# Difference steps of the recurrence: state difference formed before the transpose, warm states kept untransposed

A Trainium2 kernel in raw Bass, reviewed for correctness before it was run.

## The reference

~~~python
import numpy as np
import jax
import jax.numpy as jnp
def _softmax(x, axis=-1):
    return jax.nn.softmax(x, axis=axis)
def _gelu(x):
    return jax.nn.gelu(x, approximate=True)
def _silu(x):
    return jax.nn.silu(x)
def _sigmoid(x):
    return jax.nn.sigmoid(x)
def _layernorm(x, axis=-1, eps=1e-05):
    m = jnp.mean(x, axis=axis, keepdims=True)
    v = jnp.var(x, axis=axis, keepdims=True)
    return (x - m) / jnp.sqrt(v + eps)
def _scatter_add(tgt, idx, src, axis=0):
    return tgt.at[idx].add(src)
def _segment_sum(src, seg, n):
    return jax.ops.segment_sum(src, seg, n)
kernel_name = 'mk_adaln_ffn_d1_seqx_r2_6d2b80'
def setup_inputs(seed: int=0):
    np.random.seed(seed)
    _w = jnp.asarray
    def _rec_inputs():
        import jax
        import jax.numpy as jnp
        _rk = jax.random.key(seed)
        x = -1.394e-06 + 0.9999 * jax.random.normal(jax.random.fold_in(_rk, 1), (4, 1024, 1024), jnp.float32)
        _lenS = 1024 - jax.random.randint(jax.random.fold_in(_rk, 7), (4,), 0, max(1, 1024 // 4) + 1, jnp.int32)
        _lenS2 = 1024 - jax.random.randint(jax.random.fold_in(_rk, 8), (4,), 0, max(1, 1024 // 4) + 1, jnp.int32)
        cond_2048 = -0.00499425 + 1.0058 * jax.random.normal(jax.random.fold_in(_rk, 11), (4, 1024), jnp.float32)
        return (x, cond_2048)
    x, cond_2048 = _rec_inputs()
    def _L0_cond_setup():
        import jax, jax.numpy as jnp
        import numpy as np
        B, T, D = (16, 128, 1024)
        key = jax.random.key(seed)
        k0, k1, k2, k3 = jax.random.split(key, 4)
        scale = 1.0 / np.sqrt(D)
        return {'initial_state': jax.random.normal(k0, (B, D), jnp.float32), 'inputs': jax.random.normal(k1, (B, T, D), jnp.float32), 'W_ih': jax.random.normal(k2, (D, 3 * D), jnp.float32) * scale, 'W_hh': jax.random.normal(k3, (D, 3 * D), jnp.float32) * scale, 'b_ih': jnp.zeros((3 * D,), jnp.float32), 'b_hh': jnp.zeros((3 * D,), jnp.float32)}
    _L0_cond_all = _L0_cond_setup()
    _L0_cond_in = {k: v for k, v in _L0_cond_all.items() if k in ('W_ih', 'W_hh', 'b_ih', 'b_hh')}
    del _L0_cond_all
    def _L0_ffn_setup():
        import jax, jax.numpy as jnp
        import numpy as np
        D_MODEL = 1024
        NUM_TILES = 64
        D_SLICE = D_MODEL // NUM_TILES
        TILES_PER_CLUSTER = 8
        NUM_CLUSTERS = NUM_TILES // TILES_PER_CLUSTER
        GRID = 16
        LN_EPS = 1e-05
        DIMS = (np.arange(NUM_TILES)[:, None] * D_SLICE + np.arange(D_SLICE)[None, :]) % D_MODEL
        DIMS = jnp.asarray(DIMS, dtype=jnp.int32)
        def _forward(x, ln_gamma, ln_beta, spline_bases, spline_slopes, output_scale):
            B, S, D = x.shape
            N = B * S
            mu = jnp.mean(x, axis=-1, keepdims=True)
            var = jnp.mean(jnp.square(x - mu), axis=-1, keepdims=True)
            xn = (x - mu) * jax.lax.rsqrt(var + LN_EPS) * ln_gamma + ln_beta
            xf = xn.reshape(N, D)
            slope_sign = jnp.sign(jnp.mean(spline_slopes, axis=-1))
            tile_sigs = jnp.zeros((NUM_TILES, D), dtype=x.dtype)
            tile_sigs = tile_sigs.at[jnp.arange(NUM_TILES)[:, None], DIMS].set(slope_sign)
            cluster_sigs = jnp.sign(tile_sigs.reshape(NUM_CLUSTERS, TILES_PER_CLUSTER, D).mean(axis=1))
            cluster_assign = jnp.arange(NUM_TILES, dtype=jnp.int32) // TILES_PER_CLUSTER
            input_sigs = jnp.sign(xf)
            cluster_scores = input_sigs @ cluster_sigs.T
            best_cluster = jnp.argmax(cluster_scores, axis=-1)
            tile_scores = input_sigs @ tile_sigs.T
            in_cluster = cluster_assign[None, :] == best_cluster[:, None]
            tile_idx = jnp.argmax(jnp.where(in_cluster, tile_scores, -jnp.inf), axis=-1)
            tok_dims = DIMS[tile_idx]
            x_slice = jnp.take_along_axis(xf, tok_dims, axis=1)
            tok_min = x_slice.min(axis=1)
            tok_max = x_slice.max(axis=1)
            onehot = tile_idx[None, :] == jnp.arange(NUM_TILES)[:, None]
            tile_min = jnp.where(onehot, tok_min[None, :], jnp.inf).min(axis=1)
            tile_max = jnp.where(onehot, tok_max[None, :], -jnp.inf).max(axis=1)
            mn = tile_min[tile_idx][:, None]
            mx = tile_max[tile_idx][:, None]
            u = jnp.clip((x_slice - mn) / (mx - mn + 1e-08), 0.0, 1.0 - 1e-06)
            gi = jnp.clip((u * GRID).astype(jnp.int32), 0, GRID - 1)
            j = jnp.arange(D_SLICE)[None, :]
            b = spline_bases[tile_idx[:, None], j, gi]
            s = spline_slopes[tile_idx[:, None], j, gi]
            x_local = (u - gi.astype(u.dtype) / GRID) * GRID
            delta = (b + s * x_local) * output_scale[tile_idx][:, None]
            out = jnp.zeros_like(xf).at[jnp.arange(N)[:, None], tok_dims].set(delta)
            return x + out.reshape(B, S, D)
        key = jax.random.key(seed)
        k1, k2, k3, k4, k5, k6 = jax.random.split(key, 6)
        x = jax.random.normal(k1, (4, 2048, D_MODEL), dtype=jnp.float32)
        ln_gamma = 1.0 + 0.1 * jax.random.normal(k2, (D_MODEL,), dtype=jnp.float32)
        ln_beta = 0.1 * jax.random.normal(k3, (D_MODEL,), dtype=jnp.float32)
        spline_bases = 0.1 * jax.random.normal(k4, (NUM_TILES, D_SLICE, GRID), dtype=jnp.float32)
        spline_slopes = 0.1 + 0.1 * jax.random.normal(k5, (NUM_TILES, D_SLICE, GRID), dtype=jnp.float32)
        output_scale = 1.0 + 0.1 * jax.random.normal(k6, (NUM_TILES,), dtype=jnp.float32)
        return {'x': x, 'ln_gamma': ln_gamma, 'ln_beta': ln_beta, 'spline_bases': spline_bases, 'spline_slopes': spline_slopes, 'output_scale': output_scale}
    _L0_ffn_all = _L0_ffn_setup()
    _L0_ffn_in = {k: v for k, v in _L0_ffn_all.items() if k in ('ln_gamma', 'ln_beta', 'spline_bases', 'spline_slopes', 'output_scale')}
    del _L0_ffn_all
    return {'x': x, 'cond_2048': cond_2048, 'L0_cond_W_ih': _L0_cond_in['W_ih'], 'L0_cond_W_hh': _L0_cond_in['W_hh'], 'L0_cond_b_ih': _L0_cond_in['b_ih'], 'L0_cond_b_hh': _L0_cond_in['b_hh'], 'L0_ffn_ln_gamma': _L0_ffn_in['ln_gamma'], 'L0_ffn_ln_beta': _L0_ffn_in['ln_beta'], 'L0_ffn_spline_bases': _L0_ffn_in['spline_bases'], 'L0_ffn_spline_slopes': _L0_ffn_in['spline_slopes'], 'L0_ffn_output_scale': _L0_ffn_in['output_scale']}
def reference(x, cond_2048, L0_cond_W_ih, L0_cond_W_hh, L0_cond_b_ih, L0_cond_b_hh, L0_ffn_ln_gamma, L0_ffn_ln_beta, L0_ffn_spline_bases, L0_ffn_spline_slopes, L0_ffn_output_scale):
    import jax
    import jax.numpy as jnp
    def _L0_cond_ref(initial_state, inputs, W_ih, W_hh, b_ih, b_hh):
        import jax, jax.numpy as jnp
        import numpy as np
        B, T, D = (16, 128, 1024)
        def cell(h, x):
            gi = x @ W_ih + b_ih
            gh = h @ W_hh + b_hh
            i_r, i_z, i_n = jnp.split(gi, 3, axis=-1)
            h_r, h_z, h_n = jnp.split(gh, 3, axis=-1)
            r = jax.nn.sigmoid(i_r + h_r)
            z = jax.nn.sigmoid(i_z + h_z)
            n = jnp.tanh(i_n + r * h_n)
            h_new = (1.0 - z) * n + z * h
            return (h_new, h_new)
        xs = jnp.swapaxes(inputs, 0, 1)
        _, hs = jax.lax.scan(cell, initial_state, xs)
        return jnp.swapaxes(hs, 0, 1)
    def _L0_ffn_ref(x, ln_gamma, ln_beta, spline_bases, spline_slopes, output_scale):
        import jax, jax.numpy as jnp
        import numpy as np
        D_MODEL = 1024
        NUM_TILES = 64
        D_SLICE = D_MODEL // NUM_TILES
        TILES_PER_CLUSTER = 8
        NUM_CLUSTERS = NUM_TILES // TILES_PER_CLUSTER
        GRID = 16
        LN_EPS = 1e-05
        DIMS = (np.arange(NUM_TILES)[:, None] * D_SLICE + np.arange(D_SLICE)[None, :]) % D_MODEL
        DIMS = jnp.asarray(DIMS, dtype=jnp.int32)
        def _forward(x, ln_gamma, ln_beta, spline_bases, spline_slopes, output_scale):
            B, S, D = x.shape
            N = B * S
            mu = jnp.mean(x, axis=-1, keepdims=True)
            var = jnp.mean(jnp.square(x - mu), axis=-1, keepdims=True)
            xn = (x - mu) * jax.lax.rsqrt(var + LN_EPS) * ln_gamma + ln_beta
            xf = xn.reshape(N, D)
            slope_sign = jnp.sign(jnp.mean(spline_slopes, axis=-1))
            tile_sigs = jnp.zeros((NUM_TILES, D), dtype=x.dtype)
            tile_sigs = tile_sigs.at[jnp.arange(NUM_TILES)[:, None], DIMS].set(slope_sign)
            cluster_sigs = jnp.sign(tile_sigs.reshape(NUM_CLUSTERS, TILES_PER_CLUSTER, D).mean(axis=1))
            cluster_assign = jnp.arange(NUM_TILES, dtype=jnp.int32) // TILES_PER_CLUSTER
            input_sigs = jnp.sign(xf)
            cluster_scores = input_sigs @ cluster_sigs.T
            best_cluster = jnp.argmax(cluster_scores, axis=-1)
            tile_scores = input_sigs @ tile_sigs.T
            in_cluster = cluster_assign[None, :] == best_cluster[:, None]
            tile_idx = jnp.argmax(jnp.where(in_cluster, tile_scores, -jnp.inf), axis=-1)
            tok_dims = DIMS[tile_idx]
            x_slice = jnp.take_along_axis(xf, tok_dims, axis=1)
            tok_min = x_slice.min(axis=1)
            tok_max = x_slice.max(axis=1)
            onehot = tile_idx[None, :] == jnp.arange(NUM_TILES)[:, None]
            tile_min = jnp.where(onehot, tok_min[None, :], jnp.inf).min(axis=1)
            tile_max = jnp.where(onehot, tok_max[None, :], -jnp.inf).max(axis=1)
            mn = tile_min[tile_idx][:, None]
            mx = tile_max[tile_idx][:, None]
            u = jnp.clip((x_slice - mn) / (mx - mn + 1e-08), 0.0, 1.0 - 1e-06)
            gi = jnp.clip((u * GRID).astype(jnp.int32), 0, GRID - 1)
            j = jnp.arange(D_SLICE)[None, :]
            b = spline_bases[tile_idx[:, None], j, gi]
            s = spline_slopes[tile_idx[:, None], j, gi]
            x_local = (u - gi.astype(u.dtype) / GRID) * GRID
            delta = (b + s * x_local) * output_scale[tile_idx][:, None]
            out = jnp.zeros_like(xf).at[jnp.arange(N)[:, None], tok_dims].set(delta)
            return x + out.reshape(B, S, D)
        return _forward(x, ln_gamma, ln_beta, spline_bases, spline_slopes, output_scale)
    x = x + _L0_ffn_ref(_L0_cond_ref(cond_2048, x, L0_cond_W_ih, L0_cond_W_hh, L0_cond_b_ih, L0_cond_b_hh), L0_ffn_ln_gamma, L0_ffn_ln_beta, L0_ffn_spline_bases, L0_ffn_spline_slopes, L0_ffn_output_scale)
    return x
_drawn_inputs = setup_inputs
def setup_inputs(seed=0):
    import zlib
    import numpy as np
    out = dict(_drawn_inputs(seed))
    spreads = {'L0_cond_b_ih': (0.0, 0.1), 'L0_cond_b_hh': (0.0, 0.1)}
    factors = {'L0_ffn_ln_gamma': 5.184,
     'L0_ffn_ln_beta': 4.385,
     'L0_ffn_spline_bases': 4.708,
     'L0_ffn_spline_slopes': 8.0,
     'L0_ffn_output_scale': 8.0}
    for name, (base, spread) in spreads.items():
        noise = np.random.default_rng([zlib.crc32(name.encode()), seed]).standard_normal(out[name].shape)
        drawn = base * np.exp(spread * noise) if base else spread * noise
        out[name] = jnp.asarray(drawn.astype(out[name].dtype))
    for name, factor in factors.items():
        out[name] = (out[name] * factor).astype(out[name].dtype)
    return out
~~~

## The kernel before

This version passed the check below.

Parts that the change does not touch are left out, as marked.

~~~python
import concourse.bass as bass
from concourse import mybir
from contextlib import ExitStack
F32 = mybir.dt.float32
F16 = mybir.dt.float16
BF16 = mybir.dt.bfloat16
I32 = mybir.dt.int32
ALU = mybir.AluOpType
ACT = mybir.ActivationFunctionType
AX = mybir.AxisListType
BATCH, SEQ, D = 4, 1024, 1024
P = 128
KB = D // P
CHUNKS = 16
LEN = SEQ // CHUNKS
TOKENS = BATCH * SEQ
SETS = 2
COLS = CHUNKS // SETS * BATCH
QUARTERS = P // COLS
QF = D // QUARTERS
JB = QF // COLS
QW = 3 * QF
RZ = 2 * QF
RECORD = QW + QF
POS = SETS * COLS
WARM_HEADS = 24
WARM_FULL = 20
WARM = WARM_HEADS + WARM_FULL
TILES = LEN // 2
W_SCALE, S_SCALE = 1024.0, 256.0
UNSCALE = 1.0 / (W_SCALE * S_SCALE)
SUM_SCALE = 16.0
TOLERANCE = 2.0 ** -20
DIFF_BOUND = 2.0 ** -8
DIFF_FROM = LEN - WARM_FULL
DIFF_TILE = DIFF_FROM // 2
EARLY = DIFF_TILE - 4
ENDS_TILES = ((0, EARLY), (EARLY, TILES - 2), (TILES - 2, TILES))
ENDS_STEPS = 15
ENDS_MOST = max(b - a for a, b in ENDS_TILES)
NT = 64
SLICE = D // NT
GRID = 16
PER_CLUSTER = 8
CLUSTERS = NT // PER_CLUSTER
QSLICES = QF // SLICE
LN_EPS = 1e-5
BIG = 1e30
NBLK = 8
BW = TOKENS // NBLK
TB = BW // P
CW = 512
CBLOCKS = 3 * D // CW
KX = 2
XPARTS = KB // KX
PIECES = CBLOCKS * XPARTS
ACCS = CBLOCKS * TB
BANKS = 8
def input_product(nc, ctx, t, W_ih, W_hh, b_ih, b_hh, xT, gi_dram, slopes, gamma, beta, gamma_t, beta_t,
                  out_scale, sign_dram, x_rows, hs_dram):
    def sb(name, shape, dt=F32):
        return ctx.enter_context(nc.sbuf_tensor(name, shape, dt))
    def sem(name):
        return ctx.enter_context(nc.semaphore(name))
# ... lines 65 to 75 left out
    acc = [ctx.enter_context(nc.psum_tensor(f"acc{i}", [P, CW], F32)) for i in range(BANKS)]
# ... lines 77 to 91 left out
    with nc.Block() as block:
        @block.sync
        def _(sp):
# ... lines 95 to 113 left out
            for q in range(QUARTERS):
                sp.dma_start(bias_h[:, q], b_hh[:, q * QW:q * QW + RZ].broadcast_to([P, RZ])).then_inc(bias_loaded, 16)
            for m in range(4, PIECES):
                load_w(m, W_ih, m)
            for q in range(QUARTERS):
                sp.dma_start(t["bias_hn"][q * COLS:(q + 1) * COLS, :],
                             b_hh[:, q * QW + RZ:(q + 1) * QW].broadcast_to([COLS, QF])).then_inc(rows_loaded, 16)
            sp.dma_start(slope_rows[:].rearrange("t j g -> t (j g)"), slopes[:]).then_inc(slopes_loaded, 16)
            sp.dma_start(t["gamma_s"][:], gamma.broadcast_to([P, D])).then_inc(rows_loaded, 16)
# ... lines 123 to 149 left out
        def split_w_hi(act, j, m):
            act.wait_ge(w_loaded[j % 2], 16 * (j // 2 + 1))
            nc.scalar.activation(w_piece(w_hi, m), wstage[:, j % 2], ACT.Copy, scale=W_SCALE).then_inc(w_hi_ready, 1)
        def split_x_hi(act, n, buf, k):
            act.wait_ge(x_loaded[k // KX], n * 16 + 16)
            nc.scalar.activation(x_hi[:, buf, k:k + KX], xstage[:, k:k + KX], ACT.Copy, scale=S_SCALE).then_inc(x_hi_ready, 1)
        def store_gi(act, n, e):
            cb, tb = divmod(e, TB)
# ... lines 158 to 190 left out
        def split_w_lo(dve, j, m):
            dve.wait_ge(w_hi_ready, j + 1)
            nc.vector.scalar_tensor_tensor(out=w_piece(w_lo, m), in0=wstage[:, j % 2], scalar=W_SCALE,
                                           in1=w_piece(w_hi, m), op0=ALU.mult, op1=ALU.subtract).then_inc(w_lo_ready, 1)
        def split_x_lo(dve, n, buf, k):
            dve.wait_ge(x_hi_ready, n * XPARTS + (k // KX + 1))
            nc.vector.scalar_tensor_tensor(out=x_lo[:, buf, k:k + KX], in0=xstage[:, k:k + KX], scalar=S_SCALE,
                                           in1=x_hi[:, buf, k:k + KX], op0=ALU.mult, op1=ALU.subtract).then_inc(x_lo_ready, 1)
        def evict(dve, n, e, first):
            cb, tb = divmod(e, TB)
# ... lines 201 to 203 left out
            nc.vector.scalar_tensor_tensor(out=out_stage[:, tb], in0=acc[e % BANKS][:], scalar=UNSCALE,
                                           in1=bias_row[:].rearrange("p q f -> p (q f)")[:, cb * CW:(cb + 1) * CW],
                                           op0=ALU.mult, op1=ALU.add).then_inc(acc_free, 1)
        @block.vector
        def _(dve):
# ... lines 209 to 212 left out
            dve.wait_ge(bias_loaded, 5 * 16)
            nc.vector.tensor_tensor(bias_row[:, :, 0:RZ], bias_row[:, :, 0:RZ], bias_h[:], ALU.add).then_inc(bias_ready, 1)
            dve.wait_ge(bias_ready, 1)
            for e in range(ACCS):
                if e + XPARTS < PIECES:
                    split_w_lo(dve, e + XPARTS, e + XPARTS)
                if e == 18:
                    dve.wait_ge(slopes_loaded, 16)
                    nc.vector.tensor_reduce(slope_sum[:], slope_rows[:], AX.X, ALU.add).then_inc(slopes_summed, 1)
                if e >= 20:
                    split_x_lo(dve, 1, 1, (e - 20) * KX)
                evict(dve, 0, e, True)
            dve.wait_ge(rows_loaded, 10 * 16)
            nc.vector.tensor_tensor(t["gamma_s"][:], t["gamma_s"][:], sign_b[:], ALU.mult)
            nc.vector.tensor_tensor(t["beta_s"][:], t["beta_s"][:], sign_b[:], ALU.mult).then_inc(rows_ready, 1)
            with dve.Fori(1, NBLK - 1, 2) as n:
                for u in range(2):
# ... lines 230 to 277 left out
TILE_UNIT, CLUSTER_UNIT = 64, 272
ROW_SCALE, ROW_ID, ROW_EXT, ROW = 2 * SLICE, 2 * SLICE + 1, 2 * SLICE + 2, 2 * SLICE + 4
# ... lines 280 to 285 left out
def recurrence(nc, ctx, t, h0, gi_dram, sums_dram, states_dram, hs_dram, x_rows, y_rows, tables):
    def sb(name, shape, dt=F32):
        return ctx.enter_context(nc.sbuf_tensor(name, shape, dt))
    def pb(name, shape, dt=F32):
        return ctx.enter_context(nc.psum_tensor(name, shape, dt))
    def sem(name):
        return ctx.enter_context(nc.semaphore(name))
    def set_sems(name):
        return [sem(f"{name}_{'ab'[s]}") for s in range(SETS)]
    def slot_sems(name):
        return [[sem(f"{name}_{'ab'[s]}{u}") for u in range(2)] for s in range(SETS)]
    w_hi, w_lo, h, hi, flag = t["w_hi"], t["w_lo"], t["h"], t["hi"], t["flag"]
    lo = sb("lo", [P, SETS, JB, COLS], F16)
    h_turned = sb("h_turned", [P, SETS, JB, COLS])
    gi = sb("gi", [P, SETS, 2, RECORD])
    sums = sb("sums", [P, SETS, QW])
    saved = sb("saved", [P, SETS, 2, QW], F16)
    saved_in = [[gi[:, s, u, 0:QW].bitcast(F16).rearrange("p (a f) -> p a f", a=2) for u in range(2)] for s in range(SETS)]
    warm_state = sb("warm_state", [P, SETS, 2, QF])
    state_out = warm_state[:, :, 0]
    rz = sb("rz", [P, SETS, RZ])
    not_z = sb("not_z", [P, SETS, QF])
    rn = sb("rn", [P, SETS, QF])
    n_sum = sb("n_sum", [P, SETS, QF])
    n_act = sb("n_act", [P, SETS, QF])
    z_old = sb("z_old", [P, SETS, QF])
    new_n = n_sum
    h_start = sb("h_start", [P, SETS, QF])
    next_start = sb("next_start", [P, SETS, QF])
    gap_all = rn
    gap = sb("gap", [P, 1])
    gap_over = sb("gap_over", [P, 1])
    gap_beyond = sb("gap_beyond", [P, 1])
    diff_norm2 = sb("diff_norm2", [P, SETS, WARM_FULL + 1])
    diff_both = sb("diff_both", [P, WARM_FULL + 1])
    diff_worst = sb("diff_worst", [P, 1])
    h_tok = sb("h_tok", [P, D])
    xhat = sb("xhat", [P, D])
    signed = sb("signed", [P, D])
    signs = sb("signs", [P, D], BF16)
    row_sum = sb("row_sum", [P, 1])
    neg_mean = sb("neg_mean", [P, 1])
    square_sum = sb("square_sum", [P, 1])
# ... lines 329 to 347 left out
    rstd, shift, hits, hits_t = t["rstd"], t["shift"], t["hits"], t["hits_t"]
    rz_bank = [pb(f"rz_bank{s}", [P, 512]) for s in range(SETS)]
    n_bank = [pb(f"n_bank{s}", [P, 512]) for s in range(SETS)]
    hit_bank = pb("hit_bank", [P, 512])
    misc_bank = pb("misc_bank", [P, 512])
    affine = pb("affine", [P, TILES, 2 * SLICE])
    gi_loaded, warm_state_loaded, h_stored = (slot_sems(n) for n in ("gi_loaded", "warm_state_loaded", "h_stored"))
    rz_done, n_done = set_sems("rz_done"), set_sems("n_done")
    rz_sum_ready, hn_ready, rn_ready, n_sum_ready, z_old_ready, new_n_ready, h_ready, turned = (
        set_sems(n) for n in ("rz_sum_ready", "hn_ready", "rn_ready", "n_sum_ready", "z_old_ready", "new_n_ready", "h_ready", "turned"))
    rz_ready, not_z_ready, n_ready, hi_ready, lo_ready = (
        set_sems(n) for n in ("rz_ready", "not_z_ready", "n_ready", "hi_ready", "lo_ready"))
    saved_hi_ready, saved_lo_ready = set_sems("saved_hi_ready"), set_sems("saved_lo_ready")
    sums_stored, gi_kept, state_out_ready, state_stored, diff_seen = (
        set_sems(n) for n in ("sums_stored", "gi_kept", "state_out_ready", "state_stored", "diff_seen"))
    curves_loaded, split_step = sem("curves_loaded"), sem("split_step")
    h0_loaded, start_shifted, start_step, gap_step, gap_ready, gap_summed, pass_judged, first_judged = (
        sem(n) for n in ("h0_loaded", "start_shifted", "start_step", "gap_step", "gap_ready", "gap_summed",
                         "pass_judged", "first_judged"))
    y_begun, y_added, h_tok_loaded, sum_ready, mean_ready, square_ready, var_ready, rstd_ready, shift_ready = (
        sem(n) for n in ("y_begun", "y_added", "h_tok_loaded", "sum_ready", "mean_ready", "square_ready", "var_ready",
                         "rstd_ready", "shift_ready"))
    xhat_ready, scaled_ready, signed_ready, signs_ready, hit_ready, tile_id_ready, hit_turned, hit_t_ready, affine_ready = (
        sem(n) for n in ("xhat_ready", "scaled_ready", "signed_ready", "signs_ready", "hit_ready", "tile_id_ready", "hit_turned",
                         "hit_t_ready", "affine_ready"))
    wait_carrier = sem("wait_carrier2")
    row_known, hit_kept, picked, pick_kept = (sem(n) for n in ("row_known", "hit_kept", "picked", "pick_kept"))
    route_step, rows_split, ends_step = sem("route_step"), sem("rows_split"), sem("ends_step")
    ROUTE_STEPS = 5
    FULL, HEADS, KEPT, DIFFS, LAST = range(5)
    def pair_of(p, i):
        return p * TILES + i + WARM // 2
    def steps_to(it, u):
        return it * 2 + (u + 1)
    def from_diffs(it):
        return it * 2 - pair_of(0, DIFF_TILE) * 2
    def one(i):
        return slice(i, i + 1) if isinstance(i, int) else bass.ds(i, 1)
    def whole(rows, tile):
        return rows[one(tile)].rearrange("o q p f -> (o q p) f")
    def flat(ap):
        return ap.rearrange("p j f -> p (j f)")
    def passes(eng, body):
# ... lines 391 to 399 left out
    with nc.Block() as block:
        def pe_products(s, w, state, first, closing):
            for bank, a, b in ((rz_bank[s], 0, RZ), (n_bank[s], RZ, QW)):
# ... lines 403 to 406 left out
                if closing:
                    last.then_inc((rz_done if a == 0 else n_done)[s], 1)
        def pe_step(pe, it, u, seeds, mode=FULL):
            for s in range(SETS):
                before = it * 2 + (u + seeds)
                if mode == DIFFS:
# ... lines 413 to 418 left out
                    for bank, a, b in ((rz_bank[s], 0, RZ), (n_bank[s], RZ, QW)):
                        for part in range(2):
                            nc.tensor.matmul(bank[:, 0:b - a], t["ident_sum"][:], saved_in[s][u][:, part, a:b],
                                             start=part == 0, stop=False, skip_group_check=True)
                pe.wait_ge(hi_ready[s], before)
                if mode == FULL:
                    pe_products(s, w_hi, hi, True, False)
# ... lines 426 to 430 left out
                yield s
        def pe_run(pe, it, u, seeds, mode=FULL, after=(None, None)):
            for s in pe_step(pe, it, u, seeds, mode):
                if after[s]:
# ... lines 435 to 448 left out
        def _(pe):
# ... lines 450 to 456 left out
            def one_pass(p, first):
# ... lines 458 to 475 left out
                T = p * TILES + TILES
# ... lines 477 to 483 left out
            passes(pe, one_pass)
        def act_step(act, it, u, s, turns, mode=FULL, after_gates=None, after_tanh=None):
            n = steps_to(it, u)
            if mode == DIFFS:
                act.wait_ge(rz_done[s], n)
                nc.scalar.activation(rz[:, s], rz_bank[s][:], ACT.Sigmoid, scale=UNSCALE).then_inc(rz_ready[s], 1)
                nc.scalar.activation(not_z[:, s], rz_bank[s][:, QF:RZ], ACT.Sigmoid, scale=-UNSCALE).then_inc(not_z_ready[s], 1)
            else:
                act.wait_ge(rz_sum_ready[s], n)
                nc.scalar.activation(rz[:, s], sums[:, s, 0:RZ], ACT.Sigmoid).then_inc(rz_ready[s], 1)
                nc.scalar.activation(not_z[:, s], sums[:, s, QF:RZ], ACT.Sigmoid, scale=-1.0).then_inc(not_z_ready[s], 1)
            if after_gates:
                after_gates()
            act.wait_ge(n_sum_ready[s], n)
            nc.scalar.activation(n_act[:, s], n_sum[:, s], ACT.Tanh).then_inc(n_ready[s], 1)
            if after_tanh:
                after_tanh()
            if mode not in (DIFFS, LAST):
                act.wait_ge(turned[s], n + turns)
                nc.scalar.activation(hi[:, s], h_turned[:, s], ACT.Copy, scale=S_SCALE).then_inc(hi_ready[s], 1)
        def act_save(act, it, u, s):
            act.wait_ge(hn_ready[s], steps_to(it, u))
            act.wait_ge(sums_stored[s], it * 32 + (u * 16 + 16 - WARM_HEADS * 16))
            nc.scalar.activation(saved[:, s, 0], sums[:, s], ACT.Copy, scale=SUM_SCALE).then_inc(saved_hi_ready[s], 1)
        def act_keep(act, it, u, s):
            act.wait_ge(turned[s], steps_to(it, u))
            act.wait_ge(state_stored[s], it * 32 + (u * 16 + 32 - WARM_HEADS * 16))
            nc.scalar.activation(state_out[:, s], flat(h_turned[:, s]), ACT.Copy, scale=S_SCALE).then_inc(state_out_ready[s], 1)
        def act_diff(act, it, u, s):
            act.wait_ge(hi_ready[s], steps_to(it, u) + 2)
            nc.scalar.activation(rz[:, s, 0:QF], flat(hi[:, s]), ACT.Square,
                                 accum_out=diff_norm2[:, s, bass.ds(from_diffs(it) + (u + 1), 1)]).then_inc(diff_seen[s], 1)
        def act_sum(act, T):
            act.wait_ge(h_tok_loaded, T * 16)
            nc.scalar.activation(xhat[:], h_tok[:], ACT.Copy, accum_out=row_sum[:]).then_inc(sum_ready, 1)
        def act_squares(act, T):
            act.wait_ge(sum_ready, T)
            nc.scalar.activation(neg_mean[:], row_sum[:], ACT.Copy, scale=-1.0 / D).then_inc(mean_ready, 1)
            act.wait_ge(mean_ready, T)
            nc.scalar.activation(xhat[:], h_tok[:], ACT.Square, bias=neg_mean[:], accum_out=square_sum[:]).then_inc(square_ready, 1)
        def act_normalise(act, T, tile):
            act.wait_ge(shift_ready, T)
            nc.scalar.activation(xhat[:], h_tok[:], ACT.Identity, bias=shift[:, one(tile)], scale=rstd[:, one(tile)])\
              .then_inc(xhat_ready, 1)
        def act_signs(act, T):
            act.wait_ge(signed_ready, T)
            nc.scalar.activation(signs[:], signed[:], ACT.Sign).then_inc(signs_ready, 1)
        def act_hit(act, T, tile):
            act.wait_ge(hit_turned, T + 1)
            nc.scalar.activation(hits_t[:, one(tile)].rearrange("t o p -> t (o p)"), hit_bank[0:NT, 0:P], ACT.Copy)\
              .then_inc(hit_t_ready, 1)
        @block.scalar
        def _(act):
# ... lines 537 to 549 left out
            def one_pass(p, first):
                turns = p + 1
                for s in range(SETS):
                    act.wait_ge(turned[s], steps_to(pair_of(p, -1), 1) + turns)
                    nc.scalar.activation(hi[:, s], h_turned[:, s], ACT.Copy, scale=S_SCALE).then_inc(hi_ready[s], 1)
                for u in range(2):
                    for s in range(SETS):
# ... lines 557 to 579 left out
                T = p * TILES + TILES
# ... lines 581 to 588 left out
        def dve_step(dve, it, u, s, seeds, mode=FULL):
            n = steps_to(it, u)
            h_old, h_new = h[:, s, 1 - u], h[:, s, u]
            if mode == DIFFS:
                dve.wait_ge(n_done[s], n)
                dve.wait_ge(rz_ready[s], n)
                nc.vector.scalar_tensor_tensor(out=rn[:, s], in0=n_bank[s][:, 0:QF], scalar=UNSCALE, in1=rz[:, s, 0:QF],
                                               op0=ALU.mult, op1=ALU.mult).then_inc(rn_ready[s], 1)
            else:
                dve.wait_ge(rz_done[s], n)
                dve.wait_ge(gi_loaded[s][u], it * 64 + 64)
                nc.vector.scalar_tensor_tensor(out=sums[:, s, 0:RZ], in0=rz_bank[s][:], scalar=UNSCALE, in1=gi[:, s, u, 0:RZ],
                                               op0=ALU.mult, op1=ALU.add).then_inc(rz_sum_ready[s], 1)
                dve.wait_ge(n_done[s], n)
                nc.vector.scalar_tensor_tensor(out=sums[:, s, RZ:QW], in0=n_bank[s][:, 0:QF], scalar=UNSCALE, in1=t["bias_hn"][:],
                                               op0=ALU.mult, op1=ALU.add).then_inc(hn_ready[s], 1)
                dve.wait_ge(rz_ready[s], n)
                dve.wait_ge(hn_ready[s], n)
                nc.vector.tensor_tensor(rn[:, s], sums[:, s, RZ:QW], rz[:, s, 0:QF], ALU.mult).then_inc(rn_ready[s], 1)
            dve.wait_ge(rn_ready[s], n)
            if mode == DIFFS:
                dve.wait_ge(gi_loaded[s][u], it * 64 + 64)
            nc.vector.tensor_tensor(n_sum[:, s], rn[:, s], gi[:, s, u, QW:RECORD] if mode == DIFFS else gi[:, s, u, RZ:QW], ALU.add)\
              .then_inc(n_sum_ready[s], 1)
            nc.vector.tensor_tensor(z_old[:, s], rz[:, s, QF:RZ], h_old, ALU.mult).then_inc(z_old_ready[s], 1)
            dve.wait_ge(not_z_ready[s], n)
            dve.wait_ge(n_ready[s], n)
            nc.vector.tensor_tensor(new_n[:, s], not_z[:, s], n_act[:, s], ALU.mult).then_inc(new_n_ready[s], 1)
            dve.wait_ge(z_old_ready[s], n)
            dve.wait_ge(new_n_ready[s], n)
            if mode not in (HEADS, KEPT):
                dve.wait_ge(h_stored[s][u], it * 16 + (16 - pair_of(0, 0) * 16))
            nc.vector.tensor_tensor(h_new, new_n[:, s], z_old[:, s], ALU.add).then_inc(h_ready[s], 1)
            dve.wait_ge(h_ready[s], n)
            if mode == KEPT:
                dve.wait_ge(state_out_ready[s], it * 2 + (u + 1 - WARM_HEADS))
            nc.vector.transpose(flat(h_turned[:, s]), h_new).then_inc(turned[s], 1)
            if mode in (DIFFS, LAST):
                dve.wait_ge(turned[s], n + (seeds - 1))
                dve.wait_ge(warm_state_loaded[s][u], from_diffs(it) * 8 + 16 * (1 + u))
                if mode == DIFFS:
                    dve.wait_ge(diff_seen[s], from_diffs(it) + (u + 1))
                nc.vector.scalar_tensor_tensor(out=flat(hi[:, s]), in0=flat(h_turned[:, s]), scalar=S_SCALE, in1=warm_state[:, s, u],
                                               op0=ALU.mult, op1=ALU.subtract).then_inc(hi_ready[s], 1)
            elif mode != HEADS:
                dve_low(dve, s, n + seeds)
            if mode == KEPT:
                dve.wait_ge(saved_hi_ready[s], it * 2 + (u + 1 - WARM_HEADS))
                nc.vector.scalar_tensor_tensor(out=saved[:, s, 1], in0=sums[:, s], scalar=SUM_SCALE, in1=saved[:, s, 0],
                                               op0=ALU.mult, op1=ALU.subtract).then_inc(saved_lo_ready[s], 1)
        def dve_low(dve, s, n):
            dve.wait_ge(hi_ready[s], n)
            nc.vector.scalar_tensor_tensor(out=lo[:, s], in0=h_turned[:, s], scalar=S_SCALE, in1=hi[:, s],
                                           op0=ALU.mult, op1=ALU.subtract).then_inc(lo_ready[s], 1)
        def dve_signed(dve, T):
            dve.wait_ge(xhat_ready, T)
            nc.vector.tensor_tensor(signed[:], xhat[:], t["gamma_s"][:], ALU.mult).then_inc(scaled_ready, 1)
            dve.wait_ge(scaled_ready, T)
            nc.vector.tensor_tensor(signed[:], signed[:], t["beta_s"][:], ALU.add).then_inc(signed_ready, 1)
        def dve_route(dve, T):
            def step(ins, done):
# ... lines 650 to 668 left out
            nc.vector.scalar_tensor_tensor(out=hit_ids[:], in0=keys[:], scalar=best[:], in1=t["tile_ids"][:],
                                           op0=ALU.is_equal, op1=ALU.mult, accum_out=tile_id[:]).then_inc(tile_id_ready, 1)
        def dve_ends(dve, p, batch, part):
            a, b = ENDS_TILES[batch]
# ... lines 673 to 684 left out
            if part == 0:
                dve.wait_ge(pick_kept, p * TILES + (b + 1))
                dve.sem_inc(wait_carrier, 1)
                for s in range(SETS):
                    dve.wait_ge(sums_stored[s], (WARM_FULL + 1) * 16)
                step(1, nc.vector.tensor_tensor(scaled, t["picks"][:, a:b], of_slice(rstd[:, a:b]), ALU.mult))
                step(2, nc.vector.tensor_tensor(scaled, scaled, of_slice(shift[:, a:b]), ALU.add))
# ... lines 692 to 710 left out
        def _(dve):
# ... lines 712 to 726 left out
            def begin(p, first):
                last = steps_to(pair_of(p, -1), 1)
                for s in range(SETS):
                    dve.wait_ge(lo_ready[s], last + (p + 1))
                    if first:
                        dve.wait_ge(state_out_ready[s], WARM_FULL + 1)
                    else:
                        dve.wait_ge(h_stored[s][1], p * (TILES * 16) + 16)
# ... lines 735 to 738 left out
                for s in range(SETS):
                    nc.vector.tensor_copy(h_start[:, s], next_start[:, s])
                    nc.vector.tensor_copy(h[:, s, 1], next_start[:, s])
                    nc.vector.transpose(flat(h_turned[:, s]), next_start[:, s]).then_inc(turned[s], 1)
                for s in range(SETS):
                    dve.wait_ge(turned[s], last + (p + 1))
                    dve_low(dve, s, last + (p + 2))
            def one_pass(p, first):
                seeds = p + 2
                begin(p, first)
                for u in range(2):
                    for s in range(SETS):
                        dve_step(dve, pair_of(p, 0), u, s, seeds)
                def tile(i, modes, routed, ends=None):
                    it, T = pair_of(p, i), p * TILES + i
                    dve_step(dve, it, 0, 0, seeds, modes[0])
                    if ends is not None:
                        dve_ends(dve, 0, 0, ends)
                    dve_step(dve, it, 0, 1, seeds, modes[0])
                    if routed:
                        dve_route(dve, T - 1)
                    dve_step(dve, it, 1, 0, seeds, modes[1])
                    if ends is not None:
                        dve_ends(dve, 0, 0, ends + 1)
                    dve_step(dve, it, 1, 1, seeds, modes[1])
                    dve_signed(dve, T)
                tile(1, (FULL, FULL), False)
                with dve.Fori(2, DIFF_TILE - 2 if first else TILES) as i:
                    tile(i, (FULL, FULL), True)
                if first:
                    tile(DIFF_TILE - 2, (FULL, FULL), True, 0)
                    tile(DIFF_TILE - 1, (FULL, LAST), True, 2)
                    with dve.Fori(DIFF_TILE, TILES) as i:
                        tile(i, (DIFFS, DIFFS), True)
                    for s in range(SETS):
                        dve.sem_inc(lo_ready[s], WARM_FULL + 1)
                        dve.sem_inc(rz_sum_ready[s], WARM_FULL)
                        dve.sem_inc(hn_ready[s], WARM_FULL)
                T = p * TILES + TILES
                last = steps_to(pair_of(p, TILES - 1), 1)
                for s in range(SETS):
                    dve.wait_ge(h_ready[s], last)
                nc.vector.tensor_copy(next_start[:, 1], h[:, 0, 1]).then_inc(start_step, 1)
                dve_route(dve, T - 1)
                if not first:
                    for part in range(4):
                        dve_ends(dve, p, 0, part)
                dve_ends(dve, p, 1, 0)
                dve.wait_ge(start_step, p + 2)
                dve.wait_ge(start_shifted, p * 64 + 128)
                nc.vector.tensor_tensor(gap_all[:], next_start[:], h_start[:], ALU.subtract).then_inc(gap_step, 1)
                dve.wait_ge(gap_step, p * 2 + 1)
                nc.vector.tensor_reduce(gap[:], gap_all[:], AX.XY, ALU.max, apply_absolute_value=True).then_inc(gap_step, 1)
                dve.wait_ge(gap_step, p * 2 + 2)
                if first:
                    for s in range(SETS):
                        dve.wait_ge(diff_seen[s], WARM_FULL + 1)
                    nc.vector.tensor_scalar(gap_beyond[:], gap[:], TOLERANCE, None, ALU.is_gt).then_inc(first_judged, 1)
                    nc.vector.tensor_tensor(diff_both[:], diff_norm2[:, 0], diff_norm2[:, 1], ALU.add).then_inc(first_judged, 1)
                    dve.wait_ge(first_judged, 2)
                    nc.vector.tensor_reduce(diff_worst[:], diff_both[:], AX.X, ALU.max).then_inc(first_judged, 1)
# ... lines 800 to 814 left out
        def pool_scale(pool, T, tile):
            pool.wait_ge(square_ready, T)
            pool.sem_inc(wait_carrier, 1)
            nc.gpsimd.tensor_scalar(var_eps[:], square_sum[:], 1.0 / D, LN_EPS, ALU.mult, ALU.add).then_inc(var_ready, 1)
            pool.wait_ge(var_ready, T)
            nc.gpsimd.tensor_tensor(rstd[:, one(tile)], var_eps[:], t["neg_half"][:], ALU.pow).then_inc(rstd_ready, 1)
            pool.wait_ge(rstd_ready, T)
            nc.gpsimd.tensor_tensor(shift[:, one(tile)], neg_mean[:], rstd[:, one(tile)], ALU.mult).then_inc(shift_ready, 1)
        def pool_add(pool, T, tile):
            pool.wait_ge(h_tok_loaded, T * 16)
# ... lines 825 to 828 left out
        def pool_keep(pool, T, tile):
            pool.wait_ge(tile_id_ready, T)
            nc.gpsimd.tensor_tensor(row_f[:], tile_id[:], t["token_row"][:, one(tile)], ALU.add).then_inc(row_known, 1)
            pool.wait_ge(row_known, T * 2 - 1)
            pool.sem_inc(wait_carrier, 1)
# ... lines 834 to 847 left out
        def _(pool):
# ... lines 849 to 864 left out
            def one_pass(p, first):
                def tile(i, kept):
                    T = p * TILES + i
# ... lines 868 to 884 left out
        def gi_used(sp, it, s, u, kept=False):
            if kept:
                sp.wait_ge(gi_kept[s], it * 32 + (u * 16 + 16 - WARM_HEADS * 16))
                sp.sem_inc(wait_carrier, 1)
            sp.wait_ge(n_sum_ready[s], steps_to(it, u))
            sp.sem_inc(wait_carrier, 1)
        def store_sums(sp, it, s, u):
            record = sums_dram[bass.ds(it * 2 + (u - WARM_HEADS), 1), s].rearrange("o p f -> p (o f)")
            sp.wait_ge(gi_loaded[s][u], it * 64 + 64)
            sp.sem_inc(wait_carrier, 1)
            sp.dma_start(record[:, QW:RECORD], gi[:, s, u, RZ:QW]).then_inc(gi_kept[s], 16)
            sp.wait_ge(saved_lo_ready[s], it * 2 + (u + 1 - WARM_HEADS))
            sp.sem_inc(wait_carrier, 1)
            sp.dma_start(record[:, 0:QW], saved[:, s].rearrange("p a f -> p (a f)").bitcast(F32)).then_inc(sums_stored[s], 16)
        def store_state(sp, it, s, u):
            sp.wait_ge(state_out_ready[s], it * 2 + (u + 2 - WARM_HEADS))
            sp.sem_inc(wait_carrier, 1)
            sp.dma_start(states_dram[bass.ds(it * 2 + (u + 1 - WARM_HEADS), 1), s].rearrange("o p f -> p (o f)"), state_out[:, s])\
# ... lines 903 to 906 left out
        def load_state(sp, pos, s, u):
            sp.dma_start(warm_state[:, s, u], states_dram[bass.ds(pos - (DIFF_FROM - 1), 1), s].rearrange("o p f -> p (o f)"))\
              .then_inc(warm_state_loaded[s][u], 16)
        def store_h(sp, it, tile, s, u):
            sp.wait_ge(h_ready[s], steps_to(it, u))
            sp.sem_inc(wait_carrier, 1)
            at = (u * SETS + s) * COLS
# ... lines 914 to 926 left out
        def shift_starts(sp, it):
            sp.wait_ge(h_ready[1], steps_to(it, 1))
            sp.sem_inc(wait_carrier, 1)
            for q in range(QUARTERS):
# ... lines 931 to 935 left out
        def _(sp):
# ... lines 937 to 959 left out
            def one_pass(p, first):
# ... lines 961 to 971 left out
                if first:
                    for s in range(SETS):
                        sp.wait_ge(sums_stored[s], (WARM_FULL + 1) * 16)
                        sp.wait_ge(state_stored[s], (WARM_FULL + 2) * 16)
                    for s in range(SETS):
                        load_state(sp, DIFF_FROM - 1, s, 1)
# ... lines 978 to 987 left out
                def next_diffs(i):
                    def load(s, u):
                        load_sums(sp, i * 2 + (2 + u), s, u)
                        sp.wait_ge(hi_ready[s], steps_to(pair_of(0, i), u) + 2)
                        sp.sem_inc(wait_carrier, 1)
                        load_state(sp, i * 2 + (2 + u), s, u)
# ... lines 994 to 1013 left out
def spline(nc, ctx, t, y_slices):
    def sb(name, shape, dt=F32):
        return ctx.enter_context(nc.sbuf_tensor(name, shape, dt))
    def sem(name):
        return ctx.enter_context(nc.semaphore(name))
    rows, hits_t, curve_parts, row_i, records = t["rows"], t["hits_t"], t["curve_parts"], t["row_i"], t["records"]
    HALVES = tuple(1 << k for k in reversed(range(GRID.bit_length() - 1)))
# ... lines 1021 to 1044 left out
    CELLS = ((0, 4), (4, 18), (18, TILES))
    tok_bank = ctx.enter_context(nc.psum_tensor("tok_bank", [P, 512], F32))
    turn_bank = tok_bank[0:NT, 4 * TILES:4 * TILES + 2 * P]
    curve_bank = ctx.enter_context(nc.psum_tensor("curve_bank", [P, 7, 512], F32))
# ... lines 1049 to 1055 left out
    with nc.Block() as block:
# ... lines 1057 to 1084 left out
        def _(dve):
# ... lines 1086 to 1121 left out
            def choose(g):
# ... lines 1123 to 1131 left out
                step(nc.vector.tensor_tensor(rise[:, s], slope, local[:, s], ALU.mult))
                nc.vector.tensor_tensor(value[:, s], base, rise[:, s], ALU.add).then_inc(curve_used, 1)
                dve.wait_ge(curve_used, g + 1)
                nc.vector.tensor_tensor(delta[:, s], value[:, s], wide(per_tok[:, s, 0]), ALU.mult).then_inc(delta_ready, 1)
            for n, (a, b) in enumerate(CELLS):
                cells(n)
# ... lines 1138 to 1141 left out
        def _(pool):
            for g, (a, b) in enumerate(GROUPS):
                pool.wait_ge(delta_ready, g + 1)
                for i in range(a, b):
                    pool.indirect_dma_start(out=y_slices[:], out_offset=bass.IndirectOffsetOnAxis(ap=row_i[:, i:i + 1], axis=0),
                                            in_=delta[:, i], in_offset=None, compute_op=ALU.add).then_inc(added, 16)
            pool.wait_ge(added, 16 * TILES)
def constants(nc, t):
# ... lines 1150 to 1171 left out
def program(nc, xT, x_rows, h0, W_ih, W_hh, b_ih, b_hh, gamma, beta, gamma_t, beta_t, slopes, tables, out_scale, y):
    gi_dram = nc.dram_tensor("gi_scratch", [TOKENS, 3 * D], F32, kind="Internal").ap()
    sums_dram = nc.dram_tensor("sums_scratch", [WARM_FULL, SETS, P, RECORD], F32, kind="Internal").ap()
    states_dram = nc.dram_tensor("states_scratch", [WARM_FULL + 1, SETS, P, QF], F32, kind="Internal").ap()
    hs_dram = nc.dram_tensor("hs_scratch", [TILES, QUARTERS, P, QF], F32, kind="Internal").ap()
    sign_dram = nc.dram_tensor("sign_scratch", [NT, SLICE], F32, kind="Internal").ap()
    with ExitStack() as ctx:
# ... lines 1179 to 1187 left out
        t = {n: ctx.enter_context(nc.sbuf_tensor(n, s, d)) for n, (s, d) in shapes.items()}
        t["const_made"] = ctx.enter_context(nc.semaphore("const_made"))
# ... lines 1190 to 1193 left out
        t["picks"] = ctx.enter_context(nc.sbuf_tensor("picks", [P, TILES, SLICE], F32))
        t["rstd"] = ctx.enter_context(nc.sbuf_tensor("rstd", [P, TILES], F32))
        t["shift"] = ctx.enter_context(nc.sbuf_tensor("shift", [P, TILES], F32))
        t["row_i"] = ctx.enter_context(nc.sbuf_tensor("row_i", [P, TILES], I32))
        t["affine_parts"] = ctx.enter_context(nc.sbuf_tensor("affine_parts", [NT, 3, 2 * SLICE], BF16))
        t["hits"] = ctx.enter_context(nc.sbuf_tensor("hits", [P, TILES, NT], BF16))
        t["records"] = ctx.enter_context(nc.sbuf_tensor("records", [P, TILES, SLICE], F32))
        t["ends"] = ctx.enter_context(nc.sbuf_tensor("ends", [P, 2, NT], F32))
        t["hits_t"] = ctx.enter_context(nc.sbuf_tensor("hits_t", [NT, TILES, P], BF16))
        t["curve_parts"] = ctx.enter_context(nc.sbuf_tensor("curve_parts", [NT, 3, 2 * SLICE * GRID], BF16))
# ... lines 1204 to 1208 left out
def kernel(x, cond_2048, L0_cond_W_ih, L0_cond_W_hh, L0_cond_b_ih, L0_cond_b_hh, L0_ffn_ln_gamma, L0_ffn_ln_beta,
# ... lines 1210 to 1237 left out
    args = [nc.dram_tensor(f"in_{n}", a.shape, mybir.dt.from_np(a.dtype), kind="ExternalInput").ap() for n, a in arrays.items()]
    y = nc.dram_tensor("y", (TILES, QUARTERS, P, QF), F32, kind="ExternalOutput").ap()
# ... lines 1240 to 1244 left out
~~~

## The change

In the `DIFFS` and `LAST` steps the difference from the warm run is now formed in the untransposed layout, as `S_SCALE*new_n + (S_SCALE*z_old - warm_state)`. The second term is prepared while ScalarE still computes the tanh. The fp16 result is transposed straight into `hi`, so the state add and the fp32 transpose leave the path to the next matmul. `act_keep` therefore saves `h` instead of `h_turned`, and `turned` is topped up once after the loop.

~~~diff
--- before.py
+++ after.py
@@ -309,8 +309,10 @@
     n_sum = sb("n_sum", [P, SETS, QF])
     n_act = sb("n_act", [P, SETS, QF])
     z_old = sb("z_old", [P, SETS, QF])
     new_n = n_sum
+    old_less = sums[:, :, 0:QF]
+    diff = [sums[:, s, RZ:RZ + QF // 2].bitcast(F16) for s in range(SETS)]
     h_start = sb("h_start", [P, SETS, QF])
     next_start = sb("next_start", [P, SETS, QF])
     gap_all = rn
     gap = sb("gap", [P, 1])
@@ -359,8 +361,9 @@
         set_sems(n) for n in ("rz_ready", "not_z_ready", "n_ready", "hi_ready", "lo_ready"))
     saved_hi_ready, saved_lo_ready = set_sems("saved_hi_ready"), set_sems("saved_lo_ready")
     sums_stored, gi_kept, state_out_ready, state_stored, diff_seen = (
         set_sems(n) for n in ("sums_stored", "gi_kept", "state_out_ready", "state_stored", "diff_seen"))
+    old_less_ready, diff_made = set_sems("old_less_ready"), set_sems("diff_made")
     curves_loaded, split_step = sem("curves_loaded"), sem("split_step")
     h0_loaded, start_shifted, start_step, gap_step, gap_ready, gap_summed, pass_judged, first_judged = (
         sem(n) for n in ("h0_loaded", "start_shifted", "start_step", "gap_step", "gap_ready", "gap_summed",
                          "pass_judged", "first_judged"))
@@ -505,11 +508,11 @@
             act.wait_ge(hn_ready[s], steps_to(it, u))
             act.wait_ge(sums_stored[s], it * 32 + (u * 16 + 16 - WARM_HEADS * 16))
             nc.scalar.activation(saved[:, s, 0], sums[:, s], ACT.Copy, scale=SUM_SCALE).then_inc(saved_hi_ready[s], 1)
         def act_keep(act, it, u, s):
-            act.wait_ge(turned[s], steps_to(it, u))
+            act.wait_ge(h_ready[s], steps_to(it, u))
             act.wait_ge(state_stored[s], it * 32 + (u * 16 + 32 - WARM_HEADS * 16))
-            nc.scalar.activation(state_out[:, s], flat(h_turned[:, s]), ACT.Copy, scale=S_SCALE).then_inc(state_out_ready[s], 1)
+            nc.scalar.activation(state_out[:, s], h[:, s, u], ACT.Copy, scale=S_SCALE).then_inc(state_out_ready[s], 1)
         def act_diff(act, it, u, s):
             act.wait_ge(hi_ready[s], steps_to(it, u) + 2)
             nc.scalar.activation(rz[:, s, 0:QF], flat(hi[:, s]), ACT.Square,
                                  accum_out=diff_norm2[:, s, bass.ds(from_diffs(it) + (u + 1), 1)]).then_inc(diff_seen[s], 1)
@@ -610,28 +613,36 @@
                 dve.wait_ge(gi_loaded[s][u], it * 64 + 64)
             nc.vector.tensor_tensor(n_sum[:, s], rn[:, s], gi[:, s, u, QW:RECORD] if mode == DIFFS else gi[:, s, u, RZ:QW], ALU.add)\
               .then_inc(n_sum_ready[s], 1)
             nc.vector.tensor_tensor(z_old[:, s], rz[:, s, QF:RZ], h_old, ALU.mult).then_inc(z_old_ready[s], 1)
+            if mode in (DIFFS, LAST):
+                dve.wait_ge(z_old_ready[s], n)
+                dve.wait_ge(warm_state_loaded[s][u], from_diffs(it) * 8 + 16 * (1 + u))
+                nc.vector.scalar_tensor_tensor(out=old_less[:, s], in0=z_old[:, s], scalar=S_SCALE, in1=warm_state[:, s, u],
+                                               op0=ALU.mult, op1=ALU.subtract).then_inc(old_less_ready[s], 1)
             dve.wait_ge(not_z_ready[s], n)
             dve.wait_ge(n_ready[s], n)
             nc.vector.tensor_tensor(new_n[:, s], not_z[:, s], n_act[:, s], ALU.mult).then_inc(new_n_ready[s], 1)
             dve.wait_ge(z_old_ready[s], n)
             dve.wait_ge(new_n_ready[s], n)
+            if mode in (DIFFS, LAST):
+                dve.wait_ge(old_less_ready[s], from_diffs(it) + (u + 1))
+                nc.vector.scalar_tensor_tensor(out=diff[s], in0=new_n[:, s], scalar=S_SCALE, in1=old_less[:, s],
+                                               op0=ALU.mult, op1=ALU.add).then_inc(diff_made[s], 1)
+                dve.wait_ge(diff_made[s], from_diffs(it) + (u + 1))
+                if mode == DIFFS:
+                    dve.wait_ge(diff_seen[s], from_diffs(it) + (u + 1))
+                nc.vector.transpose(flat(hi[:, s]), diff[s]).then_inc(hi_ready[s], 1)
             if mode not in (HEADS, KEPT):
                 dve.wait_ge(h_stored[s][u], it * 16 + (16 - pair_of(0, 0) * 16))
-            nc.vector.tensor_tensor(h_new, new_n[:, s], z_old[:, s], ALU.add).then_inc(h_ready[s], 1)
-            dve.wait_ge(h_ready[s], n)
             if mode == KEPT:
                 dve.wait_ge(state_out_ready[s], it * 2 + (u + 1 - WARM_HEADS))
+            nc.vector.tensor_tensor(h_new, new_n[:, s], z_old[:, s], ALU.add).then_inc(h_ready[s], 1)
+            if mode in (DIFFS, LAST):
+                return
+            dve.wait_ge(h_ready[s], n)
             nc.vector.transpose(flat(h_turned[:, s]), h_new).then_inc(turned[s], 1)
-            if mode in (DIFFS, LAST):
-                dve.wait_ge(turned[s], n + (seeds - 1))
-                dve.wait_ge(warm_state_loaded[s][u], from_diffs(it) * 8 + 16 * (1 + u))
-                if mode == DIFFS:
-                    dve.wait_ge(diff_seen[s], from_diffs(it) + (u + 1))
-                nc.vector.scalar_tensor_tensor(out=flat(hi[:, s]), in0=flat(h_turned[:, s]), scalar=S_SCALE, in1=warm_state[:, s, u],
-                                               op0=ALU.mult, op1=ALU.subtract).then_inc(hi_ready[s], 1)
-            elif mode != HEADS:
+            if mode != HEADS:
                 dve_low(dve, s, n + seeds)
             if mode == KEPT:
                 dve.wait_ge(saved_hi_ready[s], it * 2 + (u + 1 - WARM_HEADS))
                 nc.vector.scalar_tensor_tensor(out=saved[:, s, 1], in0=sums[:, s], scalar=SUM_SCALE, in1=saved[:, s, 0],
@@ -771,8 +782,9 @@
                     with dve.Fori(DIFF_TILE, TILES) as i:
                         tile(i, (DIFFS, DIFFS), True)
                     for s in range(SETS):
                         dve.sem_inc(lo_ready[s], WARM_FULL + 1)
+                        dve.sem_inc(turned[s], WARM_FULL + 1)
                         dve.sem_inc(rz_sum_ready[s], WARM_FULL)
                         dve.sem_inc(hn_ready[s], WARM_FULL)
                 T = p * TILES + TILES
                 last = steps_to(pair_of(p, TILES - 1), 1)
~~~

## The check

The check is the build for the chip, then a run in the instruction-level simulator with its race detector on. The run must end, and the outputs must be finite and agree with the reference within bounds. The ways it can end:

A. it passes
B. a data race: two accesses to the same memory (SBUF, PSUM or DRAM) that nothing orders, a PSUM bank conflict among them
C. a semaphore race: a wait that different increments can meet, or an increment or clear that is not ordered with a wait and can change what the wait sees
D. deadlock or hang: instructions wait on each other for ever, whether the build finds the cycle, the simulator stops, or the run times out
E. NaN or inf turns up in an output or on the way
F. wrong values: finite, but they differ from the reference by more than the check allows
G. a read of memory that was never written or still holds another tile's data, or an access out of bounds
H. the build refuses the kernel: no space, an operand or instruction that the hardware rules do not allow, or a check of the builder such as low-precision accumulation
I. the chip stops the program with an error

## The review, before the run

**Sizes and aliases.** QF=256, RZ=512, QW=768. `old_less` is `sums[:, s, 0:256]`. `diff[s]` is fp32 columns 512:640 viewed as 256 fp16 values, the same kind of bitcast as `saved_in`. In `LAST`, ScalarE reads `sums[:, s, 0:RZ]`, and `rz_ready` is awaited before `old_less` is written. The `not_z` read covers 256:512 only. The hn columns are read by `rn`, and `rn_ready` is awaited. Safe.

**`act_keep`.** It waits `h_ready[s] >= steps_to(it, u)`, and `h_ready` counts one per step. `h[:, s, u]` is rewritten two steps later, after the moved `state_out_ready` wait, which covers the previous step's copy. `begin` waits for WARM_FULL + 1 before it overwrites `h[:, s, 1]`. Safe.

**Layout.** `store_state` and `load_state` copy whole [P, QF] blocks. Subtracting and then transposing gives the same `hi` layout as before. Safe.

**`turned`.** One `LAST` step and 20 `DIFFS` steps per set no longer increment it, and `sem_inc(turned[s], WARM_FULL + 1)` restores 21. Pass 1 then needs 108 + 2 = 110, which is 44 + 1 + 64 + 1. Safe.

**`warm_state` reload.** SP waits on `hi_ready`, which follows the `old_less` read. Loads for tile i+1 are issued from tile i's events, so needing them before `h_ready` closes no visible cycle. Safe as far as shown.

**`hi` reuse.** `n_done` covers the PE reads, and `diff_seen >= k + 1` covers the previous step's Square. Safe.

**`h_new` without its own wait.** The next `z_old` of that set reads it. In between, DVE waits on `rn_ready` of the other set, raised by a later DVE instruction. The code already relies on such coverage: in `begin` the copy into `h[:, s, 1]` carries no increment and is covered by `turned[s]`. Safe.

**Numerics.** Only the fp32 rounding order changes, by about one ulp of the scaled state.

**The new semaphores (least trusted).** `old_less_ready` and `diff_made` rise by one per set in `LAST` and in every `DIFFS` step. Both are awaited at `from_diffs(it) + (u + 1)`.

- `LAST` has it = 21 + 22 = 43 and u = 1. `from_diffs` = 86 − 88 = −2, so the threshold is 0. The increment that should be awaited makes the count 1.
- The first `DIFFS` step has it = 44 and u = 0, so the threshold is 1. `LAST` already left the count at 1, and this step raises it to 2.
- In general `DIFFS` step k waits for k + 1 but needs k + 2. Every such wait is already met before its own producer finishes.

The formula suits `diff_seen`, where the previous step is wanted. It is one short here.

For `old_less_ready` this does no harm. `new_n` is issued after `old_less` on the same engine, and `dve.wait_ge(new_n_ready[s], n)` uses the exact step count.

For `diff_made` nothing else helps. `scalar_tensor_tensor(out=diff[s], ...)` is followed directly by `nc.vector.transpose(flat(hi[:, s]), diff[s])`. In `LAST` only the wait for 0 stands between them. In `DIFFS` the extra `diff_seen` wait concerns an earlier ScalarE instruction. The transpose reads `sums[:, s, 512:640]` while the write may still be in the DVE pipeline. The Trainium skill page "VectorE: DVE Perf Modes" says issue order does not make a same-engine read-after-write safe without a semaphore. The rest of the kernel waits at each such place, for example on `rn_ready`, `scaled_ready` and `gap_step`.

The race detector should report the write and read of `sums` at the `LAST` step of set 0. All increments of `diff_made` come from one engine in order, so this is unordered data rather than an ambiguous semaphore. The threshold should be `from_diffs(it) + (u + 2)`.

Chances: A 7%, B 85%, C 3%, D 2%, E 0.5%, F 1.5%, G 0.5%, H 0.4%, I 0.1%.

Forecast: B

## The result

The version failed with a data race.

~~~text
RaceCondition: Single-core race (core 0)
READ(sums) without proper synchronization with prior op WRITE(sums) which is DVE instruction #2050, but this READ is only synchronized with DVE instructions through #2049.
Prior Instruction I-11966 : DVE TensorScalarPtr wait:S[old_less_ready_a]>=0 out=[dt.float16@sums_set+1024:[[3072, 128], [1, 256]]] in=[dt.float32@n_sum_set:[[512, 128], [1, 256]], 256, dt.float32@sums_set:[[1536, 128], [1, 256]]] op0=AluOpType.mult reverse0=False op1=AluOpType.add reverse1=False apply_transpose=False is_tensor_scalar_addr=False is_scalar_tensor_tensor=True is_tensor_tensor_scan=False negate_second_output=False  update:S[diff_made_a]++1
Current Instruction I-11968 : DVE StreamTranspose wait:S[diff_made_a]>=0 out=[dt.float16@hi_set:[[512, 128], [1, 256]]] in=[dt.float16@sums_set+1024:[[3072, 128], [1, 256]]]  update:S[hi_ready_a]++1
~~~

## The repair

A later version passed the same check. Against the failing version:

~~~diff
--- before.py
+++ after.py
@@ -619,22 +619,22 @@
                 dve.wait_ge(warm_state_loaded[s][u], from_diffs(it) * 8 + 16 * (1 + u))
                 nc.vector.scalar_tensor_tensor(out=old_less[:, s], in0=z_old[:, s], scalar=S_SCALE, in1=warm_state[:, s, u],
                                                op0=ALU.mult, op1=ALU.subtract).then_inc(old_less_ready[s], 1)
             dve.wait_ge(not_z_ready[s], n)
             dve.wait_ge(n_ready[s], n)
             nc.vector.tensor_tensor(new_n[:, s], not_z[:, s], n_act[:, s], ALU.mult).then_inc(new_n_ready[s], 1)
             dve.wait_ge(z_old_ready[s], n)
             dve.wait_ge(new_n_ready[s], n)
             if mode in (DIFFS, LAST):
-                dve.wait_ge(old_less_ready[s], from_diffs(it) + (u + 1))
+                dve.wait_ge(old_less_ready[s], from_diffs(it) + (u + 2))
                 nc.vector.scalar_tensor_tensor(out=diff[s], in0=new_n[:, s], scalar=S_SCALE, in1=old_less[:, s],
                                                op0=ALU.mult, op1=ALU.add).then_inc(diff_made[s], 1)
-                dve.wait_ge(diff_made[s], from_diffs(it) + (u + 1))
+                dve.wait_ge(diff_made[s], from_diffs(it) + (u + 2))
                 if mode == DIFFS:
                     dve.wait_ge(diff_seen[s], from_diffs(it) + (u + 1))
                 nc.vector.transpose(flat(hi[:, s]), diff[s]).then_inc(hi_ready[s], 1)
             if mode not in (HEADS, KEPT):
                 dve.wait_ge(h_stored[s][u], it * 16 + (16 - pair_of(0, 0) * 16))
             if mode == KEPT:
                 dve.wait_ge(state_out_ready[s], it * 2 + (u + 1 - WARM_HEADS))
             nc.vector.tensor_tensor(h_new, new_n[:, s], z_old[:, s], ALU.add).then_inc(h_ready[s], 1)
             if mode in (DIFFS, LAST):
~~~

## Why

The fault is a semaphore threshold that is one too low, between two neighbouring VectorE instructions. `scalar_tensor_tensor(out=diff[s], ...)` writes the fp16 difference and raises `diff_made[s]`. The next VectorE instruction, `nc.vector.transpose(flat(hi[:, s]), diff[s])`, reads it back. Between them stands `dve.wait_ge(diff_made[s], from_diffs(it) + (u + 1))`.

The counts show the error. WARM is 44, so `pair_of(0, i)` is i + 22. DIFF_FROM is 64 − 20 = 44, so DIFF_TILE is 22. `from_diffs(it)` is then 2·it − 88.

- `LAST` runs in tile 21 with it = 43 and u = 1. The threshold is −2 + 2 = 0, while its own increment brings the count to 1.
- The first `DIFFS` step has it = 44 and u = 0. The threshold is 1, a value `LAST` already left behind; this step's increment makes it 2.
- Every later `DIFFS` step is one short in the same way, because the formula counts `DIFFS` steps from 1 and `LAST` has also incremented.

The tool's message fits `LAST` on set 0. Both printed waits are `>=0`, a threshold that arises only in `LAST`, and the semaphores end in `_a`. The output `dt.float16@sums_set+1024` is fp32 column 512, the start of `diff[0]` in `sums`. The write is VectorE instruction #2050, and the transpose is ordered only behind instructions through #2049. That agrees with the code: the last exact wait before the pair is `dve.wait_ge(new_n_ready[s], n)`, and the `new_n` product is the VectorE instruction just before the `diff` write.

The line that cures the fault is the second one in the repair, `dve.wait_ge(diff_made[s], from_diffs(it) + (u + 2))`. `LAST` now waits for 1. The first `DIFFS` step waits for 2. The last one, with it = 53 and u = 1, waits for 18 + 3 = 21. The increments number 1 + 20 = 21 per set, so each wait is met by its own producer and none can hang. This is a true ordering, since the transpose can no longer start before the write's completion increment. It does not merely silence the checker.

The first changed line, `dve.wait_ge(old_less_ready[s], from_diffs(it) + (u + 2))`, corrects the same off-by-one. It does not appear to be needed for this failure. The instruction that reads `old_less` is I-11966, whose own wait is printed as `S[old_less_ready_a]>=0`. The report names the later transpose, not that read. The `old_less` write precedes `new_n` on VectorE, and the `new_n_ready` wait uses the exact step count.

No run with only the `diff_made` line changed is shown, so its sufficiency alone is not run. The passing run of the repaired version does show that the rest of the change passes the check: the aliases in `sums`, the moved state add, the single top-up of `turned` and the untransposed warm states.

## On a chip

It could well do harm on a chip: the Trainium skill page "VectorE: DVE Perf Modes" reports stale reads measured on trn2 when one VectorE instruction reads what the previous one wrote with no effective semaphore between them. By the code, the stale columns would hold the step's hn values seen as fp16 in `LAST`, or the previous step's difference in `DIFFS`, and would reach `hi` and the matmuls. That measurement covers a copy and a scalar operand, not this transpose, and no chip run is shown.

## The review in hindsight

The review was right on both the letter and the place. What decided it was evaluating the threshold at the first use and then for a general step of the loop: `from_diffs` = 86 − 88 = −2 in `LAST` gives a wait for 0, and the general form is that step k waits for k + 1 but needs k + 2. It also recognised that the formula suits `diff_seen`, where the previous step's increment is wanted, and does not carry over to a semaphore raised in the same step.

It kept the two new semaphores apart. It found a later exact wait on `new_n_ready` that covers `old_less`, and nothing that covers `diff`. The message bears this out: the `old_less` read carries the same empty wait, yet the transpose is what was reported. The predicted site, `LAST` of set 0, matches the printed `>=0` and the `_a` names, and the predicted threshold is the one in the repair.

## What to carry to other kernels

When a new semaphore borrows a threshold formula from an existing one, check whether that formula means "the previous step is done" or "this step is done", and evaluate it at the very first increment. A wait that works out to 0 orders nothing, and here the count stayed one too low through the whole loop. Between a VectorE write and a VectorE read of the same bytes, look for a wait that cannot be met before that write has finished, or an explicit drain; issue order alone is not enough.
